# A change to a kernel

A Trainium2 kernel in Tile for eight cores. Each change is traced through the code before it is run; then its result is given, and at the end why.

## The inputs

From the reference program:

~~~python
kernel_name = 'mk_seq_preln_d1_jaxref_r8_18b121'
~~~

The reference program's inputs, by name, type and shape, before any split over the cores:

~~~text
L0_attn_x: bfloat16 [1, 2048, 128]
L0_attn_W_Q: bfloat16 [128, 128]
L0_attn_W_K: bfloat16 [128, 128]
L0_attn_W_V: bfloat16 [128, 128]
L0_attn_W_O: bfloat16 [128, 128]
L0_ffn_router_w: bfloat16 [32, 128]
L0_ffn_router_bias: bfloat16 [32]
L0_ffn_gate_w: bfloat16 [32, 128, 128]
L0_ffn_up_w: bfloat16 [32, 128, 128]
L0_ffn_down_w: bfloat16 [32, 128, 128]
L0_ffn_sgate_w: bfloat16 [512, 128]
L0_ffn_sup_w: bfloat16 [512, 128]
L0_ffn_sdown_w: bfloat16 [128, 512]
~~~

## The kernel

This version passes the check below. Parts that the changes do not touch are left out, as marked.

~~~python
import numpy as np
import ml_dtypes
from concourse import mybir, bass
AF = mybir.ActivationFunctionType
ALU = mybir.AluOpType
AX = mybir.AxisListType
BF = mybir.dt.bfloat16
F32 = mybir.dt.float32
I32 = mybir.dt.int32
N_CORES = 8
S = 2048
D = 128
NH = 16
DK = 8
E = 32
SCALE = float(1.0 / np.sqrt(np.float32(DK)))
EPS = 1e-5
MAGIC = float(0x5F3759DF)
NBF = ml_dtypes.bfloat16
def input_shard_spec():
    return {}
def _tables():
# ... lines 23 to 28 left out
    cosf = np.tile(cos, (NH, 1))
    sinf = np.tile(sin, (NH, 1))
# ... lines 31 to 34 left out
    mask = np.zeros((N_CORES, 128, 128), dtype=np.float32)
# ... lines 36 to 62 left out
THR = 255.5
G_BLOCKS = [[0, 1], [2, 3, 4, 5], [6, 7, 8, 9], [10, 11, 12, 13], [14, 15]]
TILES = {"A1": (0, 128), "A2": (128, 64), "B": (192, 64)}
def kernel(tc, ins, outs):
# ... lines 67 to 73 left out
    ins = {k: v[:] for k, v in ins.items()}
# ... lines 75 to 80 left out
    with (
        tc.tile_pool(name="cst", bufs=1) as cst,
        tc.tile_pool(name="wrk", bufs=2) as wrk,
        tc.tile_pool(name="pp", bufs=5) as ppool,
        tc.tile_pool(name="psS", bufs=2, space=bass.MemoryType.PSUM) as psS,
        tc.tile_pool(name="psM", bufs=2, space=bass.MemoryType.PSUM) as psM,
        tc.tile_pool(name="dr", bufs=2, space=bass.MemoryType.DRAM) as drp,
        tc.tile_pool(name="psO", bufs=2, space=bass.MemoryType.PSUM) as psO,
    ):
        def ps2():
            return psS.tile([128, 2, 512], F32, name="S", tag="S")
        def ps1():
            return psM.tile([128, 512], F32, name="M", tag="M")
        def ps1b():
            return psM.tile([128, 1024], BF, name="Mb", tag="M")
        xg = []
        for gi, bl in enumerate(G_BLOCKS):
            nb = len(bl) + (2 if gi == 0 else 0)
            xg.append(cst.tile([128, nb, D], BF, name=f"x{gi}"))
        c1 = cst.tile([128, 848], BF, name="c1")
        rqm = cst.tile([128, 640], BF, name="rqm")
        wqkv = cst.tile([128, 4, D], BF, name="wqkv")
# ... lines 103 to 117 left out
        mk = rqm[:, 512:640]
        rk = [c1[:, 336:848].rearrange("p (a n) -> p a n", a=2)]
        for gi, bl in enumerate(G_BLOCKS):
# ... lines 121 to 124 left out
            r = cst.tile([128, 2, n], BF, name=f"rk{gi}")
# ... lines 126 to 129 left out
        for nm, (q0, T) in TILES.items():
            if nm == "A1":
                xo[nm] = xg[0][:, 0, :]
            else:
                xt_ = cst.tile([T, D], BF, name="xo" + nm)
                nc.sync.dma_start(out=xt_[:], in_=xown[:, q0:q0 + T, :].rearrange("o p d -> p (o d)"))
                xo[nm] = xt_[:]
        rwl = cst.tile([32, D], BF, name="rwl")
        nc.sync.dma_start(out=rwl[:], in_=rw)
        rbb = cst.tile([128, E], BF, name="rbb")
        nc.sync.dma_start(out=rbb[:], in_=rb.unsqueeze(0).to_broadcast([128, E]))
        gT = cst.tile([128, E, 128], BF, name="gT")
        uT = cst.tile([128, E, 128], BF, name="uT")
        dT = cst.tile([128, E, 128], BF, name="dT")
        sgT = cst.tile([128, 4, 128], BF, name="sgT")
        suT = cst.tile([128, 4, 128], BF, name="suT")
        sdT = cst.tile([128, 4, 128], BF, name="sdT")
        def dma_t(dst, src2d):
            nc.sync.dma_start_transpose(out=dst.rearrange("p e f -> p (e f)").unsqueeze(1), in_=src2d)
# ... lines 149 to 156 left out
        for gi, bl in enumerate(G_BLOCKS):
            v = cst.tile([128, len(bl), NH, 9], BF, name=f"vaug{gi}")
            nc.gpsimd.memset(v[:, :, :, 8:9], 1.0)
            vaug.append(v)
        zz = cst.tile([128, 512], BF, name="zz")
        nc.vector.memset(zz[:], 0.0)
        ones = cst.tile([128, 128], BF, name="ones")
        nc.gpsimd.memset(ones[:], 1.0)
        epst = cst.tile([128, 1], F32, name="epst")
        nc.vector.memset(epst[:], EPS)
        sel = cst.tile([32, E, 128], BF, name="sel")
        hmx = cst.tile([128, NH, 128], BF, name="hmx", tag="hmx")
        nc.gpsimd.tensor_copy(out=hmx[:], in_=hm.unsqueeze(2).to_broadcast([128, NH, 128]))
        def newton_ops(src, n, tag, res):
            v = wrk.tile([128, n], F32, name="v" + tag)
            ib = wrk.tile([128, n], I32, name="ib" + tag)
            y0 = wrk.tile([128, n], F32, name="y0" + tag)
# ... lines 174 to 176 left out
            def it_ops(it, y):
                a = wrk.tile([128, n], F32, name=f"a{it}" + tag)
                b = wrk.tile([128, n], F32, name=f"b{it}" + tag)
                y2 = wrk.tile([128, n], F32, name=f"y{it + 1}" + tag)
                ops.append(lambda: nc.vector.tensor_tensor(out=a[:], in0=y[:], in1=y[:], op=ALU.mult))
                ops.append(lambda: nc.vector.scalar_tensor_tensor(out=b[:], in0=a[:], scalar=-0.5, in1=v[:], op0=ALU.mult, op1=ALU.mult))
                ops.append(lambda: nc.vector.scalar_tensor_tensor(out=y2[:], in0=b[:], scalar=1.5, in1=y[:], op0=ALU.add, op1=ALU.mult))
                return y2
# ... lines 185 to 187 left out
        def zip_ops(a, b):
            for i in range(max(len(a), len(b))):
                if i < len(b):
                    b[i]()
                if i < len(a):
                    a[i]()
        def stats(mv, st, xt, idx, off):
            for k, i in enumerate(idx):
                nc.vector.bn_stats(out=st[:, off + k, :], in_=xt[:, i, :])
            for k, i in enumerate(idx):
                nc.vector.bn_aggr(out=mv[:, off + k, :], in_=st[:, off + k, :])
        xn = {gi: cst.tile([128, len(bl) + (2 if gi == 0 else 0), D], BF, name=f"xn{gi}") for gi, bl in enumerate(G_BLOCKS)}
        def lnst(xt, idx, tag):
            n = len(idx)
            st = wrk.tile([128, n, 6], F32, name="st" + tag)
            mv = wrk.tile([128, n, 2], F32, name="mv" + tag)
            stats(mv, st, xt, idx, 0)
            return mv
        def lnsd(mv, n, tag):
            sd = wrk.tile([128, n], F32, name="sd" + tag)
            nc.scalar.activation(out=sd[:], in_=mv[:, :, 1], func=AF.Sqrt, bias=epst[:])
            return sd
        def lnap(gi, idx, mv, sd, tag):
            r = wrk.tile([128, len(idx)], F32, name="r" + tag)
            nc.vector.reciprocal(out=r[:], in_=sd[:])
            for k, i in enumerate(idx):
                nc.vector.tensor_scalar(out=xn[gi][:, i, :], in0=xg[gi][:, i, :], scalar1=mv[:, k, 0:1], scalar2=r[:, k:k + 1], op0=ALU.subtract, op1=ALU.mult)
        kT = [cst.tile([128, len(bl) * 128], BF, name=f"kT{gi}") for gi, bl in enumerate(G_BLOCKS)]
        qm = {nm: cst.tile([128, NH, T], BF, name="qm" + nm) for nm, (q0, T) in TILES.items()}
        wT = cst.tile([128, 6, D], BF, name="wT")
        warm = cst.tile([128, 1], F32, name="warm")
        def transp(gi, idx, xT, eng):
            pt = ps1b()
            for k, i in enumerate(idx):
                nc.tensor.transpose(pt[:, k * 128:(k + 1) * 128], xn[gi][:, i, :], ident)
            if eng == "act":
                nc.scalar.copy(out=xT[:], in_=pt[:, 0:len(idx) * 128])
            else:
                nc.vector.tensor_copy(out=xT[:], in_=pt[:, 0:len(idx) * 128])
        def proj_rope(lw, a, rhs, tab, n, tag):
            pk = ps1()
            nc.tensor.matmul(pk[:, 0:n], lhsT=wT[:, lw + a, :], rhs=rhs, start=True, stop=True)
            t = wrk.tile([128, n], BF, name=f"t{a}" + tag)
            nc.vector.tensor_tensor(out=t[:], in0=tab[:, a, :], in1=pk[:, 0:n], op=ALU.mult)
            return t
        def proj_v(gi, xk, eng):
            nb = len(G_BLOCKS[gi])
            pv = ps1()
            for i in range(nb):
                nc.tensor.matmul(pv[:, i * 128:(i + 1) * 128], lhsT=xk[:, i * 128:(i + 1) * 128], rhs=wT[:, 4, :], start=True, stop=True)
            dst = vaug[gi][:, :, :, 0:8].rearrange("p b h d -> p (b h) d")
            srcv = pv[:, 0:nb * 128].rearrange("p (bh d) -> p bh d", d=8)
            if eng == "act":
                nc.scalar.copy(out=dst, in_=srcv)
            else:
                nc.vector.tensor_copy(out=dst, in_=srcv)
        mvr = cst.tile([128, 10, 2], F32, name="mvr")
        str_ = cst.tile([128, 10, 6], F32, name="str")
        goff = {2: 0, 3: 4, 4: 8}
        yr = {}
        def stat_ops(gi):
            ops = []
            n = len(G_BLOCKS[gi])
            for i in range(n):
                ops.append(lambda i=i: nc.vector.bn_stats(out=str_[:, goff[gi] + i, :], in_=xg[gi][:, i, :]))
            for i in range(n):
                ops.append(lambda i=i: nc.vector.bn_aggr(out=mvr[:, goff[gi] + i, :], in_=str_[:, goff[gi] + i, :]))
            return ops
        def rest_ln():
            for f in stat_ops(2):
                f()
            yield 1
            zip_ops(newton_ops(mvr[:, 0:4, 1], 4, "a", yr), stat_ops(3) + stat_ops(4))
            ready.add(2)
            yield 8
            zip_ops(newton_ops(mvr[:, 4:10, 1], 6, "b", yr), [])
            ready.add(3)
            ready.add(4)
            yield 1
        ready = set()
        def xn_rest(gi):
            for i in range(len(G_BLOCKS[gi])):
                k = goff[gi] + i
                nc.vector.tensor_scalar(out=xn[gi][:, i, :], in0=xg[gi][:, i, :], scalar1=mvr[:, k, 0:1], scalar2=(yr["ya"][:, k:k + 1] if gi == 2 else yr["yb"][:, k - 4:k - 3]), op0=ALU.subtract, op1=ALU.mult)
        done_groups = set()
        def group(gi):
            nb = len(G_BLOCKS[gi])
            kn = nb * 128
            tag = f"g{kn}"
            xT = wrk.tile([128, kn], BF, name="xT" + tag)
            if gi > 1:
                while gi not in ready:
                    yield 1
                xn_rest(gi)
                yield 2
            transp(gi, range(nb), xT, "dve")
            yield 1
            t0 = proj_rope(0, 0, xT[:], rk[gi], kn, tag)
            yield 1
            t1 = proj_rope(0, 1, xT[:], rk[gi], kn, tag)
            (nc.vector if gi == 1 else nc.gpsimd).tensor_tensor(out=kT[gi][:], in0=t0[:], in1=t1[:], op=ALU.add)
            yield 1
            proj_v(gi, xT[:], "dve")
            done_groups.add(gi)
        def blk(j):
            for gi, bl in enumerate(G_BLOCKS):
                if j in bl:
                    return gi, bl.index(j)
        def o_alloc():
            o = psO.tile([128, 512], F32, name="O", tag="O")
            nc.tensor.matmul(o[:], lhsT=zz[:, 0:128], rhs=zz[:], start=True, stop=True, skip_group_check=True)
            return o
        ob_of = {}
        def items_of(nm, js):
            q0, T = TILES[nm]
            return [(j, max(0, 16 * j - q0), 16 * j >= q0) for j in js]
# ... lines 304 to 326 left out
        def emit_E(s):
            ps, tot = s
            pt = ppool.tile([128, 2, 512], BF, name="P", tag="P")
            nc.scalar.activation(out=pt[:, :, 0:tot], in_=ps[:, :, 0:tot], func=AF.Exp, scale=SCALE)
            return pt
        def emit_PV(u, pt):
            nm, js, half = u
            q0, T = TILES[nm]
            o, obase = ob_of[nm]
            for gl in range(2):
                g = half * 2 + gl
                off = 0
                for (j, qo, diag) in items_of(nm, js):
                    n = T - qo
                    gi, bi = blk(j)
                    for v in range(4):
                        h = 4 * g + v
                        nc.tensor.matmul(
                            o[32 * v:32 * v + 9, obase + g * T + qo:obase + (g + 1) * T],
                            lhsT=vaug[gi][:, bi, h, :],
                            rhs=pt[:, gl, off + v * n:off + (v + 1) * n],
                            start=False, stop=False, tile_position=(0, 32 * v), skip_group_check=True)
                    off += 4 * n
        ob = {nm: cst.tile([T, D], BF, name="ob" + nm) for nm, (q0, T) in TILES.items()}
        fpay = cst.tile([1, 32], BF, name="fpay")
        fall = cst.tile([1, N_CORES, 32], BF, name="fall")
        st_ = {}
        def chain(nm, wt, af, ab):
            q0, T = TILES[nm]
            o, obase = ob_of[nm]
            oT = wrk.tile([128, 4 * T], BF, name="oT" + nm)
            nc.vector.tensor_copy(out=oT[:], in_=o[:, obase:obase + 4 * T])
            yield wt[0]
            pt = ab()
            for g in range(4):
                nc.tensor.transpose(pt[0:T, g * 128:(g + 1) * 128], oT[:, g * T:(g + 1) * T], ident)
            pv = pt[0:T, 0:512].rearrange("p (h r) -> p h r", r=32)
            rs = wrk.tile([T, NH], F32, name="rs" + nm)
            nc.vector.reciprocal(out=rs[:], in_=pv[:, :, 8])
            at = wrk.tile([T, NH, DK], BF, name="at" + nm)
            nc.vector.tensor_tensor(out=at[:], in0=pv[:, :, 0:8], in1=rs[:].unsqueeze(2).to_broadcast([T, NH, DK]), op=ALU.mult)
            good = wrk.tile([T, NH], F32, name="good" + nm)
            nc.gpsimd.tensor_scalar(out=good[:], in0=rs[:], scalar1=1e-25, scalar2=None, op0=ALU.is_ge)
            good2 = wrk.tile([T, NH], F32, name="goodb" + nm)
            nc.gpsimd.tensor_scalar(out=good2[:], in0=rs[:], scalar1=1e20, scalar2=None, op0=ALU.is_le)
            okq = cst.tile([T, NH], BF, name="okq" + nm)
            nc.gpsimd.tensor_tensor(out=okq[:], in0=good[:], in1=good2[:], op=ALU.mult)
            okt[nm] = okq
            yield from chain_rest(nm, at, wt, af, ab)
        okt = {}
        def chain_rest(nm, at, wt, af, ab):
# ... lines 378 to 381 left out
            aT = wrk.tile([128, T], BF, name="aT" + nm)
# ... lines 383 to 386 left out
            x1 = wrk.tile([T, D], F32, name="x1" + nm)
            nc.vector.tensor_tensor(out=x1[:], in0=xo[nm], in1=py[0:T, 0:128], op=ALU.add)
            st1 = wrk.tile([T, 6], F32, name="st1" + nm)
            nc.vector.bn_stats(out=st1[:], in_=x1[:])
            mv = wrk.tile([T, 2], F32, name="mv1" + nm)
            nc.vector.bn_aggr(out=mv[:], in_=st1[:])
            v = wrk.tile([T, 1], F32, name="vc" + nm)
            nc.vector.tensor_scalar(out=v[:], in0=mv[:, 1:2], scalar1=EPS, scalar2=None, op0=ALU.add)
            ib = wrk.tile([T, 1], I32, name="ic" + nm)
            nc.vector.tensor_scalar(out=ib[:], in0=v[:].bitcast(I32), scalar1=1, scalar2=None, op0=ALU.logical_shift_right)
            y = wrk.tile([T, 1], F32, name="yc" + nm)
            nc.vector.tensor_scalar(out=y[:].bitcast(I32), in0=ib[:], scalar1=-1.0, scalar2=MAGIC, op0=ALU.mult, op1=ALU.add)
            for it, c in ((0, -3.0), (1, -12.0)):
                a = wrk.tile([T, 1], F32, name=f"ac{it}" + nm)
                nc.vector.scalar_tensor_tensor(out=a[:], in0=y[:], scalar=v[:], in1=y[:], op0=ALU.mult, op1=ALU.mult)
                z = wrk.tile([T, 1], F32, name=f"zc{it}" + nm)
                nc.vector.scalar_tensor_tensor(out=z[:], in0=a[:], scalar=c, in1=y[:], op0=ALU.add, op1=ALU.mult)
                y = z
            xnc = wrk.tile([T, D], BF, name="xnc" + nm)
# ... lines 406 to 409 left out
            x2T = wrk.tile([128, T], BF, name="x2T" + nm)
# ... lines 411 to 415 left out
            lg = wrk.tile([T, E], F32, name="lg" + nm)
            nc.vector.tensor_tensor(out=lg[:], in0=rbb[0:T, :], in1=pl[0:T, 0:E], op=ALU.add)
            nmx = wrk.tile([T, 1], F32, name="nm" + nm)
            mx = wrk.tile([T, 8], F32, name="mx" + nm)
            nc.vector.max(out=mx[:], in_=lg[:])
            pe = wrk.tile([T, E], F32, name="pe" + nm)
            zs = wrk.tile([T, 1], F32, name="zs" + nm)
            if nm == "B":
                nc.vector.tensor_scalar(out=nmx[:], in0=mx[:, 0:1], scalar1=-0.5, scalar2=None, op0=ALU.mult)
                th = wrk.tile([T, E], F32, name="th" + nm)
                yield wt[5]
                nc.scalar.activation(out=th[:], in_=lg[:], func=AF.Tanh, bias=nmx[:], scale=0.5)
                den = wrk.tile([T, E], F32, name="den" + nm)
                nc.vector.tensor_scalar(out=den[:], in0=th[:], scalar1=-1.0, scalar2=1.0, op0=ALU.mult, op1=ALU.add)
                nc.vector.reciprocal(out=den[:], in_=den[:])
                nc.vector.scalar_tensor_tensor(out=pe[:], in0=th[:], scalar=1.0, in1=den[:], op0=ALU.add, op1=ALU.mult, accum_out=zs[:])
# ... lines 432 to 435 left out
            pmk = wrk.tile([T, E], F32, name="pmk" + nm)
            s4 = wrk.tile([T, 1], F32, name="s4" + nm)
            nc.vector.scalar_tensor_tensor(out=pmk[:], in0=lg[:], scalar=mx[:, 3:4], in1=pe[:], op0=ALU.is_ge, op1=ALU.mult, accum_out=s4[:])
            dn = wrk.tile([T, 1], F32, name="dn" + nm)
            nc.vector.tensor_scalar(out=dn[:], in0=zs[:], scalar1=1e-12, scalar2=s4[:], op0=ALU.mult, op1=ALU.max)
            rd = wrk.tile([T, 1], F32, name="rd" + nm)
            nc.vector.reciprocal(out=rd[:], in_=dn[:])
            wg = wrk.tile([T, E], BF, name="wg" + nm)
# ... lines 444 to 447 left out
            wgT = wrk.tile([32, T], BF, name="wgT" + nm)
# ... lines 449 to 452 left out
            wd = drp.tile([E, T], BF, name="wd" + nm)
            nc.sync.dma_start(out=wd[:], in_=wgT[:])
            xw = cst.tile([128, E, T], BF, name="xw" + nm)
            wb = cst.tile([128, E, T], BF, name="wb" + nm, tag="wb" + nm)
            for hf in range(2):
                es = slice(hf * 16, hf * 16 + 16)
                nc.sync.dma_start(out=wb[:, es, :].rearrange("p e n -> p (e n)"), in_=wd[es, :].rearrange("e n -> (e n)").unsqueeze(0).to_broadcast([128, 16 * T]))
            yield 6
            for q in range(4):
                es = slice(q * 8, q * 8 + 8)
                eng = nc.gpsimd if q == 3 else nc.vector
                eng.tensor_tensor(out=xw[:, es, :], in0=x2T[:].unsqueeze(1).to_broadcast([128, 8, T]), in1=wb[:, es, :], op=ALU.mult)
            xwd[nm] = xw
        xwd = {}
        LST = [("s", e) for e in range(4)] + [("r", e) for e in range(E)]
        def wof(it):
            kind, e = it
            return (gT[:, e, :], uT[:, e, :], dT[:, e, :]) if kind == "r" else (sgT[:, e, :], suT[:, e, :], sdT[:, e, :])
        yac = {}
        def down(hh, sub):
            off = 0
            for nm, k in sub:
                T = TILES[nm][1]
                nc.tensor.matmul(yac[nm], lhsT=hh[:, off:off + T], rhs=wof(LST[k])[2], start=False, stop=False, skip_group_check=True)
                off += T
                if k == 35:
                    nc.vector.tensor_tensor(out=ob[nm][0:T, :], in0=st_[nm][0][:], in1=yac[nm], op=ALU.add)
        def pack(ents, width):
            res, cur, w = [], [], 0
            for nm, k in ents:
                T = TILES[nm][1]
                if w + T > width:
                    res.append(cur)
                    cur, w = [], 0
                cur.append((nm, k))
                w += T
            if cur:
                res.append(cur)
            return res
        sgof = {}
        def gate(pair, name):
            pg = ps2().rearrange("p a b -> p (a b)")
            off = 0
            sg = wrk.tile([128, 1024], BF, name="sgp", bufs=6)
            for nm, k in pair:
                T = TILES[nm][1]
                nc.tensor.matmul(pg[:, off:off + T], lhsT=wof(LST[k])[0], rhs=st_[nm][1][:], start=True, stop=True)
                sgof[(nm, k)] = (sg, off)
                off += T
            nc.scalar.activation(out=sg[:, 0:off], in_=pg[:, 0:off], func=AF.Silu)
        def up(ch, mode, raw=False):
            pu = ps1()
            off = 0
            for nm, k in ch:
                T = TILES[nm][1]
                kind, e = LST[k]
                ur = xwd[nm][:, e, :] if kind == "r" and not raw else st_[nm][1][:]
                nc.tensor.matmul(pu[:, off:off + T], lhsT=wof(LST[k])[1], rhs=ur, start=True, stop=True)
                off += T
            sg, so = sgof[ch[0]]
            hh = cst.tile([128, 512], BF, name=f"tB{ch[0][1]}") if raw else wrk.tile([128, 512], BF, name="hh", bufs=6)
            if mode == "pool":
                uu = wrk.tile([128, 512], BF, name="uu", bufs=3)
                nc.scalar.copy(out=uu[:, 0:off], in_=pu[:, 0:off])
                nc.gpsimd.tensor_tensor(out=hh[:, 0:off], in0=sg[:, so:so + off], in1=uu[:, 0:off], op=ALU.mult)
            else:
                nc.vector.tensor_tensor(out=hh[:, 0:off], in0=sg[:, so:so + off], in1=pu[:, 0:off], op=ALU.mult)
            return hh, ch
        def weight_b(e0, n):
            T = 64
            x1, x2T, wgT = st_["B"]
            if "B" not in xwd:
                xwd["B"] = cst.tile([128, E, T], BF, name="xwB")
            pb = psO.tile([128, 512], F32, name="O", tag="O")
            for k in range(n):
                nc.tensor.matmul(pb[:, k * T:(k + 1) * T], lhsT=sel[:, e0 + k, :], rhs=wgT[:], start=True, stop=True)
            wb = wrk.tile([128, 512], BF, name="wbB", bufs=3)
            nc.scalar.copy(out=wb[:, 0:n * T], in_=pb[:, 0:n * T])
            nc.vector.tensor_tensor(out=xwd["B"][:, e0:e0 + n, :], in0=x2T[:].unsqueeze(1).to_broadcast([128, n, T]), in1=wb[:, 0:n * T].rearrange("p (e n) -> p e n", n=T), op=ALU.mult)
        every = {}
        ov = outs[0][:][0].rearrange("(i c) d -> i c d", c=N_CORES)
        def send(nms):
            shared = []
            for nm in nms:
                q0, T = TILES[nm]
                every[nm] = cst.tile([T, N_CORES, D], BF, name="ev" + nm)
                shared.append(every[nm][:])
            with tc.collective(replica_groups=[list(range(N_CORES))], shared_outs=shared, sems=len(nms)) as cc:
                for i, nm in enumerate(nms):
                    cc.remote_dma_broadcast_einops(every[nm][:], ob[nm][:], remote_sem=cc.sems[i], repeat="R p f -> S p R f")
                for i, nm in enumerate(nms):
                    cc.wait_inc(cc.sems[i], 16, acquire=[every[nm][:]])
            for nm in nms:
                q0, T = TILES[nm]
                nc.sync.dma_start(out=ov[q0:q0 + T], in_=every[nm][:])
        def local_flag():
            pf = ps1()
            for i, nm in enumerate(("A1", "A2", "B")):
                T = TILES[nm][1]
                nc.tensor.matmul(pf[:, 0:NH], lhsT=ones[0:T, :], rhs=okt[nm][:], start=(i == 0), stop=(i == 2))
            nc.vector.tensor_scalar(out=fpay[:, 0:NH], in0=pf[0:1, 0:NH], scalar1=THR, scalar2=None, op0=ALU.is_ge)
            nc.vector.tensor_scalar(out=fpay[:, NH:32], in0=pf[0:1, 0:NH], scalar1=THR, scalar2=None, op0=ALU.is_ge)
            with tc.collective(replica_groups=[list(range(N_CORES))], shared_outs=[fall[:]], sems=1) as cc:
                cc.remote_dma_broadcast_einops(fall[:], fpay[:], remote_sem=cc.sems[0], repeat="R p f -> S p R f")
                cc.wait_inc(cc.sems[0], 16, acquire=[fall[:]])
        def exact_attention(nm, mcol, pos):
            q0, T = TILES[nm]
            p0 = q0 % 128
            kidx = wrk.tile([T, S], F32, name="xs", bufs=1)
            nc.sync.dma_start(out=kidx[:], in_=kidx_d.to_broadcast([T, S]))
            mask = cst.tile([T, S], F32, name="xmask", tag="wbA1")
            nc.vector.tensor_scalar(out=mask[:], in0=kidx[:], scalar1=pos[0:T, mcol:mcol + 1], scalar2=-1e30, op0=ALU.is_gt, op1=ALU.mult)
            at = wrk.tile([T, NH, DK], BF, name="at" + nm)
            for h in range(NH):
                sm = wrk.tile([T, S], F32, name="xs", bufs=1)
# ... lines 568 to 573 left out
                nb = wrk.tile([T, 1], F32, name="xnb")
                nc.vector.tensor_reduce(out=nb[:], in_=sm[:], axis=AX.X, op=ALU.max)
                nb2 = wrk.tile([T, 1], F32, name="xnb2")
                nc.vector.tensor_scalar(out=nb2[:], in0=nb[:], scalar1=-SCALE, scalar2=None, op0=ALU.mult)
                pe = cst.tile([T, S], BF, name="xp", tag="hmx")
                zs = wrk.tile([T, 1], F32, name="xz")
                nc.scalar.activation(out=pe[:], in_=sm[:], func=AF.Exp, scale=SCALE, bias=nb2[:], accum_out=zs[:])
                rz = wrk.tile([T, 1], F32, name="xrz")
                nc.vector.reciprocal(out=rz[:], in_=zs[:])
                pT = wrk.tile([128, 16, T], BF, name="xpT", bufs=1)
# ... lines 584 to 588 left out
                po = psO.tile([128, 512], F32, name="O", tag="O")
# ... lines 590 to 594 left out
        def fallback():
            pos = wrk.tile([128, 3], F32, name="xpos", bufs=1)
# ... lines 597 to 599 left out
            for nm, mcol in (("A1", 0), ("A2", 1), ("B", 2)):
                T = TILES[nm][1]
# ... lines 602 to 608 left out
            for e0 in range(0, E, 8):
                weight_b(e0, 8)
            for nm in ("A1", "A2", "B"):
                for pr_ in pack([(nm, k) for k in range(36)], 1024):
                    gate(pr_, "x")
                    for ch in pack(pr_, 512):
                        down(*up(ch, "dve"))
            send(["A1", "A2", "B"])
        rwT = cst.tile([128, E], BF, name="rwT")
        def warm_pe(o, n, w=512):
            for _ in range(n):
                nc.tensor.matmul(o[:, 0:w], lhsT=zz[:, 0:128], rhs=zz[:, 0:w], start=False, stop=False, skip_group_check=True)
        EN = mybir.EngineType
        with tc.manual_schedule(engines={EN.PE, EN.Activation, EN.DVE}):
# ... lines 623 to 636 left out
            xTk = wrk.tile([128, 256], BF, name="xTk")
# ... lines 638 to 649 left out
            xTq = wrk.tile([128, 256], BF, name="xTq")
# ... lines 651 to 662 left out
            qT = wrk.tile([128, 256], BF, name="qT")
            nc.vector.tensor_tensor(out=qT[:], in0=tq0[:], in1=tq1[:], op=ALU.add)
            def q_heads(nm, h0, h1):
                q0, T = TILES[nm]
                nc.vector.tensor_tensor(out=qm[nm][:, h0:h1, :], in0=qT[:, q0:q0 + T].unsqueeze(1).to_broadcast([128, h1 - h0, T]), in1=hmx[:, h0:h1, 0:T], op=ALU.mult)
# ... lines 668 to 670 left out
            def U(nm, js):
                us.append((nm, js, 0))
                us.append((nm, js, 1))
# ... lines 674 to 678 left out
            N = len(us)
# ... lines 680 to 682 left out
            S_ = {0: emit_S(us[0]), 1: emit_S(us[1])}
# ... lines 684 to 687 left out
            q_heads("B", 0, 16)
            def rwprep():
                p = ps1()
                nc.tensor.matmul(p[:, 0:E], lhsT=rwl[:], rhs=c1[0:32, 0:32], start=True, stop=True)
                nc.vector.tensor_copy(out=rwT[:], in_=p[:, 0:E])
                nc.gpsimd.tensor_copy(out=sel[:], in_=pm[0:32, 0:32].unsqueeze(2).to_broadcast([32, E, 128]))
                yield 1
            fill = []
            def run_fill():
                for f in list(fill):
                    if f[1] > 0:
                        f[1] -= 1
                    if f[1] == 0:
                        try:
                            f[1] = next(f[0])
                        except StopIteration:
                            fill.remove(f)
            def start(g):
                fill.append([g, 0])
            at = {0: [run_order], 1: [rest_ln()], 5: [group(2)], 14: [group(3), rwprep()], 20: [group(4)]}
            W = (2, 2, 1, 4, 1, 2, 2)
            for u in range(N):
# ... lines 710 to 720 left out
                for nm in ("A1", "A2"):
                    if last[nm] == u:
                        start(chain(nm, W, ps1, ps1b))
        with tc.manual_schedule(engines={EN.PE, EN.Activation}):
# ... lines 725 to 728 left out
            def bf():
                return psO.tile([128, 512], F32, name="O", tag="O")
            def bb():
                return psO.tile([128, 1024], BF, name="Ob", tag="O")
            cb = chain("B", (1, 2, 1, 5, 1, 1, 3), bf, bb)
            start(cb)
            run_fill()
            ents = [("A1", k) for k in range(36)] + [("A2", k) for k in range(36)]
            pairs = pack(ents, 1024)
            entb = [("B", k) for k in range(36)]
            pb_ = pack(entb, 1024)
            lag = []
            def push(h):
                lag.append(h)
                if len(lag) > 2:
                    down(*lag.pop(0))
            prs = {nm: pack([(nm, k) for k in range(36)], 1024) for nm in ("A1", "A2", "B")}
            prs["B"] = [[("B", k) for k in range(0, 4)] + [("B", k) for k in range(4, 12)], [("B", k) for k in range(12, 28)], [("B", k) for k in range(28, 36)]]
            work = [("A1", p_) for p_ in prs["A1"]]
            rest = [("A2", p_) for p_ in prs["A2"]]
            tB = {}
            ci = 0
            added = False
            def next_pair():
                nonlocal added
                if not added and "B" in st_:
                    work[:0] = [("B", p_) for p_ in prs["B"]]
                    added = True
                if not work and rest:
                    work.extend(rest)
                    rest.clear()
                return work.pop(0) if work else None
            cur = next_pair()
            gate(cur[1], "a")
            while cur:
                nx = next_pair()
                if nx:
                    gate(nx[1], "a")
                if cur[0] == "B":
                    p_ = cur[1]
                    chs = [p_[0:4], p_[4:12]] if p_[0][1] == 0 else pack(p_, 512)
                else:
                    chs = pack(cur[1], 512)
                for ch in chs:
                    run_fill()
                    mode = "pool" if ci % 3 == 1 else "dve"
                    ci += 1
                    if cur[0] == "B":
                        hh, _ = up(ch, mode, raw=True)
                        if ch[0][1] == 0:
                            push((hh, ch))
                        else:
                            tB[ch[0][1]] = (hh, ch)
                    else:
                        push(up(ch, mode))
                cur = nx
                if cur is None:
                    cur = next_pair()
                    if cur:
                        gate(cur[1], "a")
            while fill:
                run_fill()
            wgT = st_["B"][2]
            for half in range(2):
                pb = ps2()
                for k in range(16):
                    nc.tensor.matmul(pb[:, k // 8, (k % 8) * 64:(k % 8 + 1) * 64], lhsT=sel[:, 16 * half + k, :], rhs=wgT[:], start=True, stop=True)
                for q in range(2):
                    t_, ch = tB[4 + 16 * half + 8 * q]
                    hh = wrk.tile([128, 512], BF, name="hh", bufs=6)
                    if q == 1:
                        wb = wrk.tile([128, 512], BF, name="wbB", bufs=3)
                        nc.scalar.copy(out=wb[:], in_=pb[:, q, :])
                        nc.vector.tensor_tensor(out=hh[:], in0=t_[:], in1=wb[:], op=ALU.mult)
                    else:
                        nc.vector.tensor_tensor(out=hh[:], in0=t_[:], in1=pb[:, q, :], op=ALU.mult)
                    push((hh, ch))
            local_flag()
            while lag:
                down(*lag.pop(0))
        send(["A1", "A2", "B"])
        fl = wrk.tile([128, 1], I32, name="flag")
# ... lines 811 to 815 left out
~~~

## The check

Each version is built for the chip and then run in the instruction-level simulator with its race detector on. The run must end, and the outputs must be finite and agree with the reference within bounds. A version can fail by a data race, a semaphore race, a deadlock, NaN or inf, wrong values, a read of memory that it has not written, or a refusal by the build. The simulator fills memory that was never written with NaN and refuses most reads of bytes that still belong to an earlier tile. Tile gives a tile its slot at its first write; tiles of one tag take their slots in the order in which the code first writes them, while other ready work may be reordered; a deadlock over slots is found when the kernel is built. The race detector takes semaphore waits and drains, with what follows from them, as order. Queue order serves between TensorE's matmuls and transposes, except in the row-tile case below; on another engine it does not order a compute instruction's write after an earlier compute instruction's read, whatever the distance. It also counts as data races, when nothing orders them, two engines on one PSUM bank and 32-partition quadrant, reads included; two matmuls from different row tiles of one tiling mode into one bank and quadrant; and two Pool instructions in which different Q7 cores both read or both write the same 16 partitions, the cores being counted from each operand's start partition. A wait on an engine's compute instruction covers its earlier compute instructions. Most reads of SBUF or PSUM bytes last written under another tensor's name are refused, padding included.

## Change 1, to the kernel above

~~~diff
--- before.py
+++ after.py
@@ -392,15 +392,19 @@
             nc.vector.bn_aggr(out=mv[:], in_=st1[:])
             v = wrk.tile([T, 1], F32, name="vc" + nm)
             nc.vector.tensor_scalar(out=v[:], in0=mv[:, 1:2], scalar1=EPS, scalar2=None, op0=ALU.add)
+            hook()
             ib = wrk.tile([T, 1], I32, name="ic" + nm)
             nc.vector.tensor_scalar(out=ib[:], in0=v[:].bitcast(I32), scalar1=1, scalar2=None, op0=ALU.logical_shift_right)
             y = wrk.tile([T, 1], F32, name="yc" + nm)
             nc.vector.tensor_scalar(out=y[:].bitcast(I32), in0=ib[:], scalar1=-1.0, scalar2=MAGIC, op0=ALU.mult, op1=ALU.add)
+            hook()
             for it, c in ((0, -3.0), (1, -12.0)):
                 a = wrk.tile([T, 1], F32, name=f"ac{it}" + nm)
                 nc.vector.scalar_tensor_tensor(out=a[:], in0=y[:], scalar=v[:], in1=y[:], op0=ALU.mult, op1=ALU.mult)
+                hook()
                 z = wrk.tile([T, 1], F32, name=f"zc{it}" + nm)
                 nc.vector.scalar_tensor_tensor(out=z[:], in0=a[:], scalar=c, in1=y[:], op0=ALU.add, op1=ALU.mult)
+                hook()
                 y = z
             xnc = wrk.tile([T, D], BF, name="xnc" + nm)
             nc.vector.tensor_scalar(out=xnc[:], in0=x1[:], scalar1=mv[:, 0:1], scalar2=y[:], op0=ALU.subtract, op1=ALU.mult)
@@ -415,9 +419,11 @@
             nc.tensor.matmul(pl[0:T, 0:E], lhsT=x2T[:], rhs=rwT[:], start=True, stop=True)
             lg = wrk.tile([T, E], F32, name="lg" + nm)
             nc.vector.tensor_tensor(out=lg[:], in0=rbb[0:T, :], in1=pl[0:T, 0:E], op=ALU.add)
+            hook()
             nmx = wrk.tile([T, 1], F32, name="nm" + nm)
             mx = wrk.tile([T, 8], F32, name="mx" + nm)
             nc.vector.max(out=mx[:], in_=lg[:])
+            hook()
             pe = wrk.tile([T, E], F32, name="pe" + nm)
             zs = wrk.tile([T, 1], F32, name="zs" + nm)
             if nm == "B":
@@ -427,7 +433,9 @@
                 nc.scalar.activation(out=th[:], in_=lg[:], func=AF.Tanh, bias=nmx[:], scale=0.5)
                 den = wrk.tile([T, E], F32, name="den" + nm)
                 nc.vector.tensor_scalar(out=den[:], in0=th[:], scalar1=-1.0, scalar2=1.0, op0=ALU.mult, op1=ALU.add)
+                hook()
                 nc.vector.reciprocal(out=den[:], in_=den[:])
+                hook()
                 nc.vector.scalar_tensor_tensor(out=pe[:], in0=th[:], scalar=1.0, in1=den[:], op0=ALU.add, op1=ALU.mult, accum_out=zs[:])
             else:
                 nc.vector.tensor_scalar(out=nmx[:], in0=mx[:, 0:1], scalar1=-1.0, scalar2=None, op0=ALU.mult)
@@ -436,10 +444,13 @@
             pmk = wrk.tile([T, E], F32, name="pmk" + nm)
             s4 = wrk.tile([T, 1], F32, name="s4" + nm)
             nc.vector.scalar_tensor_tensor(out=pmk[:], in0=lg[:], scalar=mx[:, 3:4], in1=pe[:], op0=ALU.is_ge, op1=ALU.mult, accum_out=s4[:])
+            hook()
             dn = wrk.tile([T, 1], F32, name="dn" + nm)
             nc.vector.tensor_scalar(out=dn[:], in0=zs[:], scalar1=1e-12, scalar2=s4[:], op0=ALU.mult, op1=ALU.max)
+            hook()
             rd = wrk.tile([T, 1], F32, name="rd" + nm)
             nc.vector.reciprocal(out=rd[:], in_=dn[:])
+            hook()
             wg = wrk.tile([T, E], BF, name="wg" + nm)
             nc.vector.tensor_scalar(out=wg[:], in0=pmk[:], scalar1=rd[:], scalar2=None, op0=ALU.mult)
             yield wt[6]
@@ -452,83 +463,97 @@
                 return
             wd = drp.tile([E, T], BF, name="wd" + nm)
             nc.sync.dma_start(out=wd[:], in_=wgT[:])
-            xw = cst.tile([128, E, T], BF, name="xw" + nm)
-            wb = cst.tile([128, E, T], BF, name="wb" + nm, tag="wb" + nm)
+            wb = cst.tile([128, E * T], BF, name="wb" + nm, tag="wb" + nm)
             for hf in range(2):
-                es = slice(hf * 16, hf * 16 + 16)
-                nc.sync.dma_start(out=wb[:, es, :].rearrange("p e n -> p (e n)"), in_=wd[es, :].rearrange("e n -> (e n)").unsqueeze(0).to_broadcast([128, 16 * T]))
-            yield 6
-            for q in range(4):
-                es = slice(q * 8, q * 8 + 8)
-                eng = nc.gpsimd if q == 3 else nc.vector
-                eng.tensor_tensor(out=xw[:, es, :], in0=x2T[:].unsqueeze(1).to_broadcast([128, 8, T]), in1=wb[:, es, :], op=ALU.mult)
-            xwd[nm] = xw
-        xwd = {}
+                nc.sync.dma_start(out=wb[:, hf * 16 * T:(hf + 1) * 16 * T], in_=wd[hf * 16:hf * 16 + 16, :].rearrange("e n -> (e n)").unsqueeze(0).to_broadcast([128, 16 * T]))
+            wbS[nm] = wb
+        wbS = {}
+        dq = []
+        def hook():
+            if dq:
+                dq.pop(0)()
         LST = [("s", e) for e in range(4)] + [("r", e) for e in range(E)]
         def wof(it):
             kind, e = it
             return (gT[:, e, :], uT[:, e, :], dT[:, e, :]) if kind == "r" else (sgT[:, e, :], suT[:, e, :], sdT[:, e, :])
         yac = {}
-        def down(hh, sub):
+        CH = {"A1": [(k, k + 4) for k in range(0, 36, 4)]}
+        CH["A2"] = CH["B"] = [(0, 4), (4, 12), (12, 20), (20, 28), (28, 36)]
+        sgof = {}
+        uA1 = cst.tile([128, 36 * 128], BF, name="uA1")
+        def pairs_of(nm):
+            c = CH[nm]
+            return [(nm, c[i:i + 2]) for i in range(0, len(c), 2)]
+        def gate(pair):
+            nm, chs = pair
+            T = TILES[nm][1]
+            pg = ps2().rearrange("p a b -> p (a b)")
+            sg = wrk.tile([128, 1024], BF, name="sgp", bufs=6)
             off = 0
-            for nm, k in sub:
-                T = TILES[nm][1]
-                nc.tensor.matmul(yac[nm], lhsT=hh[:, off:off + T], rhs=wof(LST[k])[2], start=False, stop=False, skip_group_check=True)
-                off += T
-                if k == 35:
-                    nc.vector.tensor_tensor(out=ob[nm][0:T, :], in0=st_[nm][0][:], in1=yac[nm], op=ALU.add)
-        def pack(ents, width):
-            res, cur, w = [], [], 0
-            for nm, k in ents:
-                T = TILES[nm][1]
-                if w + T > width:
-                    res.append(cur)
-                    cur, w = [], 0
-                cur.append((nm, k))
-                w += T
-            if cur:
-                res.append(cur)
-            return res
-        sgof = {}
-        def gate(pair, name):
-            pg = ps2().rearrange("p a b -> p (a b)")
-            off = 0
-            sg = wrk.tile([128, 1024], BF, name="sgp", bufs=6)
-            for nm, k in pair:
-                T = TILES[nm][1]
-                nc.tensor.matmul(pg[:, off:off + T], lhsT=wof(LST[k])[0], rhs=st_[nm][1][:], start=True, stop=True)
-                sgof[(nm, k)] = (sg, off)
-                off += T
+            for (k0, k1) in chs:
+                sgof[(nm, k0)] = sg[:, off:off + (k1 - k0) * T]
+                for k in range(k0, k1):
+                    nc.tensor.matmul(pg[:, off:off + T], lhsT=wof(LST[k])[0], rhs=st_[nm][1][:], start=True, stop=True)
+                    off += T
             nc.scalar.activation(out=sg[:, 0:off], in_=pg[:, 0:off], func=AF.Silu)
-        def up(ch, mode, raw=False):
+        def ups(nm, k0, k1):
+            T = TILES[nm][1]
             pu = ps1()
-            off = 0
-            for nm, k in ch:
-                T = TILES[nm][1]
-                kind, e = LST[k]
-                ur = xwd[nm][:, e, :] if kind == "r" and not raw else st_[nm][1][:]
-                nc.tensor.matmul(pu[:, off:off + T], lhsT=wof(LST[k])[1], rhs=ur, start=True, stop=True)
-                off += T
-            sg, so = sgof[ch[0]]
-            hh = cst.tile([128, 512], BF, name=f"tB{ch[0][1]}") if raw else wrk.tile([128, 512], BF, name="hh", bufs=6)
-            if mode == "pool":
-                uu = wrk.tile([128, 512], BF, name="uu", bufs=3)
-                nc.scalar.copy(out=uu[:, 0:off], in_=pu[:, 0:off])
-                nc.gpsimd.tensor_tensor(out=hh[:, 0:off], in0=sg[:, so:so + off], in1=uu[:, 0:off], op=ALU.mult)
-            else:
-                nc.vector.tensor_tensor(out=hh[:, 0:off], in0=sg[:, so:so + off], in1=pu[:, 0:off], op=ALU.mult)
-            return hh, ch
-        def weight_b(e0, n):
-            T = 64
-            x1, x2T, wgT = st_["B"]
-            if "B" not in xwd:
-                xwd["B"] = cst.tile([128, E, T], BF, name="xwB")
-            pb = psO.tile([128, 512], F32, name="O", tag="O")
-            for k in range(n):
-                nc.tensor.matmul(pb[:, k * T:(k + 1) * T], lhsT=sel[:, e0 + k, :], rhs=wgT[:], start=True, stop=True)
-            wb = wrk.tile([128, 512], BF, name="wbB", bufs=3)
-            nc.scalar.copy(out=wb[:, 0:n * T], in_=pb[:, 0:n * T])
-            nc.vector.tensor_tensor(out=xwd["B"][:, e0:e0 + n, :], in0=x2T[:].unsqueeze(1).to_broadcast([128, n, T]), in1=wb[:, 0:n * T].rearrange("p (e n) -> p e n", n=T), op=ALU.mult)
+            for k in range(k0, k1):
+                nc.tensor.matmul(pu[:, (k - k0) * T:(k - k0 + 1) * T], lhsT=wof(LST[k])[1], rhs=st_[nm][1][:], start=True, stop=True)
+            return pu[:, 0:(k1 - k0) * T]
+        def ups_a1():
+            while "A1" not in st_:
+                yield 1
+            for (k0, k1) in CH["A1"]:
+                pu = ups("A1", k0, k1)
+                nc.vector.tensor_copy(out=uA1[:, k0 * 128:k1 * 128], in_=pu)
+                yield 1
+        class Chunk:
+            def __init__(self, nm, k0, k1, pool):
+                self.nm, self.k0, self.k1, self.pool = nm, k0, k1, pool
+                self.T = TILES[nm][1]
+                self.w = (k1 - k0) * self.T
+                self.shared = k0 == 0
+            def U(self):
+                if self.nm == "A1":
+                    self.u = uA1[:, self.k0 * 128:self.k1 * 128]
+                    self.pool = False
+                    return
+                self.u = ups(self.nm, self.k0, self.k1)
+                if self.pool:
+                    uu = wrk.tile([128, 512], BF, name="uu", bufs=3)
+                    nc.scalar.copy(out=uu[:, 0:self.w], in_=self.u)
+                    self.u = uu[:, 0:self.w]
+            def mk(self, name, bufs):
+                return wrk.tile([128, 512], BF, name=name, bufs=bufs)[:, 0:self.w]
+            def Tm(self):
+                if self.shared:
+                    self.hh = self.t = self.mk("hh", 6)
+                elif self.nm == "B":
+                    self.t = cst.tile([128, 512], BF, name=f"tB{self.k0}")[:]
+                else:
+                    self.t = self.mk("tt", 5)
+                eng = nc.gpsimd if self.pool else nc.vector
+                eng.tensor_tensor(out=self.t, in0=sgof[(self.nm, self.k0)], in1=self.u, op=ALU.mult)
+            def H(self, wb=None, eng=None):
+                if self.shared:
+                    return
+                if wb is None:
+                    wb = wbS[self.nm][:, (self.k0 - 4) * self.T:(self.k1 - 4) * self.T]
+                self.hh = self.mk("hh", 6)
+                (eng or nc.vector).tensor_tensor(out=self.hh, in0=self.t, in1=wb, op=ALU.mult)
+            def Dn(self):
+                for k in range(self.k0, self.k1):
+                    T = self.T
+                    nc.tensor.matmul(yac[self.nm], lhsT=self.hh[:, (k - self.k0) * T:(k - self.k0 + 1) * T], rhs=wof(LST[k])[2], start=False, stop=False, skip_group_check=True)
+                if self.k1 == 36:
+                    nc.vector.tensor_tensor(out=ob[self.nm][:], in0=st_[self.nm][0][:], in1=yac[self.nm], op=ALU.add)
+        def wide_b(half):
+            pb = ps2()
+            for k in range(16):
+                nc.tensor.matmul(pb[:, k // 8, (k % 8) * 64:(k % 8 + 1) * 64], lhsT=sel[:, 16 * half + k, :], rhs=st_["B"][2][:], start=True, stop=True)
+            return pb
         every = {}
         ov = outs[0][:][0].rearrange("(i c) d -> i c d", c=N_CORES)
         def send(nms):
@@ -606,13 +631,28 @@
             yac["A1"] = yb[0:128, 0:128]
             yac["A2"] = yb[0:64, 128:256]
             yac["B"] = yb[0:64, 256:384]
-            for e0 in range(0, E, 8):
-                weight_b(e0, 8)
             for nm in ("A1", "A2", "B"):
-                for pr_ in pack([(nm, k) for k in range(36)], 1024):
-                    gate(pr_, "x")
-                    for ch in pack(pr_, 512):
-                        down(*up(ch, "dve"))
+                cs = {}
+                if nm == "A1":
+                    for _ in ups_a1():
+                        pass
+                for pr_ in pairs_of(nm):
+                    gate(pr_)
+                    for (k0, k1) in pr_[1]:
+                        cs[k0] = c = Chunk(nm, k0, k1, False)
+                        c.U()
+                        c.Tm()
+                        if nm != "B":
+                            c.H()
+                            c.Dn()
+                if nm == "B":
+                    cs[0].Dn()
+                    for half in range(2):
+                        pb = wide_b(half)
+                        for q in range(2):
+                            c = cs[4 + 16 * half + 8 * q]
+                            c.H(wb=pb[:, q, :])
+                            c.Dn()
             send(["A1", "A2", "B"])
         rwT = cst.tile([128, E], BF, name="rwT")
         def warm_pe(o, n, w=512):
@@ -704,8 +744,9 @@
                             fill.remove(f)
             def start(g):
                 fill.append([g, 0])
-            at = {0: [run_order], 1: [rest_ln()], 5: [group(2)], 14: [group(3), rwprep()], 20: [group(4)]}
+            at = {0: [run_order], 1: [rest_ln()], 5: [group(2)], 14: [group(3), rwprep()], 20: [group(4)], 22: [ups_a1()]}
             W = (2, 2, 1, 4, 1, 2, 2)
+            W1 = (1, 1, 1, 4, 1, 2, 2)
             for u in range(N):
                 for g in at.get(u, []):
                     start(g)
@@ -720,8 +761,8 @@
                 emit_PV(us[u], pt)
                 for nm in ("A1", "A2"):
                     if last[nm] == u:
-                        start(chain(nm, W, ps1, ps1b))
-        with tc.manual_schedule(engines={EN.PE, EN.Activation}):
+                        start(chain(nm, W1 if nm == "A1" else W, ps1, ps1b))
+        with tc.manual_schedule(engines={EN.PE, EN.Activation, EN.DVE}):
             ybank = o_alloc()
             yac["A1"] = ybank[0:128, 0:128]
             yac["A2"] = ybank[0:64, 128:256]
@@ -730,82 +771,93 @@
                 return psO.tile([128, 512], F32, name="O", tag="O")
             def bb():
                 return psO.tile([128, 1024], BF, name="Ob", tag="O")
-            cb = chain("B", (1, 2, 1, 5, 1, 1, 3), bf, bb)
-            start(cb)
-            run_fill()
-            ents = [("A1", k) for k in range(36)] + [("A2", k) for k in range(36)]
-            pairs = pack(ents, 1024)
-            entb = [("B", k) for k in range(36)]
-            pb_ = pack(entb, 1024)
-            lag = []
-            def push(h):
-                lag.append(h)
-                if len(lag) > 2:
-                    down(*lag.pop(0))
-            prs = {nm: pack([(nm, k) for k in range(36)], 1024) for nm in ("A1", "A2", "B")}
-            prs["B"] = [[("B", k) for k in range(0, 4)] + [("B", k) for k in range(4, 12)], [("B", k) for k in range(12, 28)], [("B", k) for k in range(28, 36)]]
-            work = [("A1", p_) for p_ in prs["A1"]]
-            rest = [("A2", p_) for p_ in prs["A2"]]
-            tB = {}
-            ci = 0
+            start(chain("B", (1, 2, 1, 4, 1, 1, 2), bf, bb))
+            work = pairs_of("A1")
+            rest = pairs_of("A2")
             added = False
             def next_pair():
                 nonlocal added
                 if not added and "B" in st_:
-                    work[:0] = [("B", p_) for p_ in prs["B"]]
+                    work[:0] = pairs_of("B")
                     added = True
                 if not work and rest:
                     work.extend(rest)
                     rest.clear()
                 return work.pop(0) if work else None
+            def flush():
+                while dq:
+                    dq.pop(0)()
+            hist = []
+            fin = []
+            cB = {}
+            flagged = False
+            ci = 0
+            hci = 0
+            def step(c):
+                nonlocal flagged, hci
+                n = len(hist)
+                if n >= 1 and hist[n - 1] is not None:
+                    p_ = hist[n - 1]
+                    if p_.pool:
+                        p_.Tm()
+                    else:
+                        dq.append(p_.Tm)
+                    hook()
+                if n >= 4 and hist[n - 4] is not None:
+                    p_ = hist[n - 4]
+                    if p_.nm != "B":
+                        hci += 1
+                        if hci % 3 == 0:
+                            p_.H(eng=nc.gpsimd)
+                        else:
+                            dq.append(p_.H)
+                run_fill()
+                flush()
+                if c is not None:
+                    c.U()
+                if n >= 6 and hist[n - 6] is not None:
+                    p_ = hist[n - 6]
+                    if p_.nm != "B" or p_.shared:
+                        p_.Dn()
+                if not flagged and "B" in st_:
+                    flagged = True
+                    local_flag()
+                hist.append(c)
             cur = next_pair()
-            gate(cur[1], "a")
+            gate(cur)
             while cur:
                 nx = next_pair()
                 if nx:
-                    gate(nx[1], "a")
-                if cur[0] == "B":
-                    p_ = cur[1]
-                    chs = [p_[0:4], p_[4:12]] if p_[0][1] == 0 else pack(p_, 512)
-                else:
-                    chs = pack(cur[1], 512)
-                for ch in chs:
-                    run_fill()
-                    mode = "pool" if ci % 3 == 1 else "dve"
+                    gate(nx)
+                for (k0, k1) in cur[1]:
+                    c = Chunk(cur[0], k0, k1, ci % 2 == 1)
                     ci += 1
                     if cur[0] == "B":
-                        hh, _ = up(ch, mode, raw=True)
-                        if ch[0][1] == 0:
-                            push((hh, ch))
-                        else:
-                            tB[ch[0][1]] = (hh, ch)
-                    else:
-                        push(up(ch, mode))
+                        cB[k0] = c
+                    step(c)
                 cur = nx
                 if cur is None:
                     cur = next_pair()
                     if cur:
-                        gate(cur[1], "a")
+                        gate(cur)
+            for i in range(6):
+                step(None)
             while fill:
                 run_fill()
-            wgT = st_["B"][2]
+            pbs = [wide_b(0), wide_b(1)]
+            order = []
             for half in range(2):
-                pb = ps2()
-                for k in range(16):
-                    nc.tensor.matmul(pb[:, k // 8, (k % 8) * 64:(k % 8 + 1) * 64], lhsT=sel[:, 16 * half + k, :], rhs=wgT[:], start=True, stop=True)
                 for q in range(2):
-                    t_, ch = tB[4 + 16 * half + 8 * q]
-                    hh = wrk.tile([128, 512], BF, name="hh", bufs=6)
+                    c = cB[4 + 16 * half + 8 * q]
                     if q == 1:
-                        wb = wrk.tile([128, 512], BF, name="wbB", bufs=3)
-                        nc.scalar.copy(out=wb[:], in_=pb[:, q, :])
-                        nc.vector.tensor_tensor(out=hh[:], in0=t_[:], in1=wb[:], op=ALU.mult)
+                        wb = wrk.tile([128, 512], BF, name="wbB", bufs=2)
+                        nc.scalar.copy(out=wb[:], in_=pbs[half][:, q, :])
+                        c.H(wb=wb[:])
                     else:
-                        nc.vector.tensor_tensor(out=hh[:], in0=t_[:], in1=pb[:, q, :], op=ALU.mult)
-                    push((hh, ch))
-            local_flag()
-            while lag:
-                down(*lag.pop(0))
+                        c.H(wb=pbs[half][:, q, :])
+                    order.append(c)
+            for c in order:
+                c.Dn()
         send(["A1", "A2", "B"])
         fl = wrk.tile([128, 1], I32, name="flag")
         nc.vector.tensor_reduce(out=fl[0:1, :], in_=fall[:].rearrange("p r o -> p (r o)"), axis=AX.X, op=ALU.min)
~~~

### Trace

1. Hunks in order.
- `chain_rest` gains `hook()` calls between DVE instructions.
- The tail of `chain_rest`: `xw` and its four multiplies go; `wb` (cst, tag `"wb" + nm`, [128, E*T]) stays and is handed out as `wbS[nm] = wb`.
- `down`/`pack`/`up`/`weight_b` become `Chunk`, `ups`, `ups_a1`, `wide_b`, with new tiles `uA1` [128, 4608] bf16, `tt` (5 bufs) and tags hh, uu, sgp, M, S.
- The fallback loop uses `Chunk`.
- The schedule starts `ups_a1()` at u=22, and A1 uses `W1`.
- The second manual block adds DVE; it uses `step`, `dq`, an early `local_flag`, and a tail with two `wide_b`.

2. Hooks: what can they pop? `dq` is empty in the first block and in fallback. In `step`, `dq` was flushed in the previous trip, so `hook()` pops the one `p_.Tm` just appended. Only an `H` can then sit in `dq` while `run_fill()` runs, and `flush()` empties it. Those closures allocate only hh/tt tiles. `hook` is a kernel local bound before any chain runs, which closes the name question.

3. Shapes of gate and ups. A1 has 9 chunks of 4*128=512 columns; pairs are 1024 and a last 512. A2/B chunks are 256, 512, 512, 512, 512; pairs are 768, 1024, 512. Each matmul writes 64 or 128 columns at a multiple of its width, so none crosses column 512 of the two-bank `pg`. `ups` fills at most one bank. Each of these matmuls has start=True and none accumulates, so the cleared bits do not matter.

4. Is `uA1` written before it is read? `gate(cur)` already needs `st_["A1"]`, so by step 0 `ups_a1` is past its wait. It yields 1, so each `run_fill()` writes one chunk until all are written: at least 0:512 is written by the end of step 0, step 1 reads chunk 0 in `Tm`, step 2 reads chunk 1 (written by step 1 at latest), and step 9 reads chunk 8 (written by step 8). B chunks in between only add trips. The read trails the write on every trip.

5. PSUM tag M, 2 slots, main path. `pu` of chunk n stays open until `Tm` at step n+1, which comes before `run_fill()`; pool chunks are copied out by ACT at once. `ups_a1` evacuates with `nc.vector.tensor_copy(out=uA1[...` directly. `local_flag` takes one slot while at most `pu` of the current chunk holds the other, if the chain of A2 is over by then. No cycle appears in the printed lines; the part of `chain_rest` holding tiles over a yield is left out.

6. Rotating SBUF tags in the main path.
- `tt`: written at n-1, read at n-4, so four are alive of 5.
- `hh`: H at n-4, Dn at n-6, so about three plus up to two early shared ones, of 6.
- `sgp`: about three of 6.
- Tail: four `H` before the first `Dn`, four hh of 6, the older ones having been drained by the six `step(None)`.

These fit.

7. Pool operands: `Tm` on gpsimd reads `uu` and `sg`, both SBUF; `H(eng=nc.gpsimd)` reads `t` and `wb`, both SBUF. The PSUM page of the Trainium skill bars GpSimd from PSUM, and no PSUM operand reaches it, since A1 sets `self.pool = False` and others copy through `uu`. In the tail, ACT reads `pbs[half][:, q, :]` for q=1 and DVE for q=0: one is bank 1 of the tile, the other bank 0, so no bank is shared.

8. The moved read: `wb`. Before, `wb` was read inside `chain_rest` itself (`in1=wb[:, es, :]` into `xw`), so its last reader came before that call ended. Now the reader is `H`: `wb = wbS[self.nm][:, (self.k0 - 4) * self.T:...`. In the main path this only lengthens its life. But the tag is shared: `mask = cst.tile([T, S], F32, name="xmask", tag="wbA1")`, with cst at bufs=1. So who takes that one slot, and in which order, in `fallback`?

9. Fallback by hand. `for nm, mcol in (("A1", 0), ("A2", 1), ("B", 2)):` has its body partly left out (602 to 608). The printed use of `st_[nm]` afterwards, and `at` being made per tile, mean that `exact_attention` and `chain_rest` run there for each nm. Slot wbA1 is then written in code order:
- trip A1: xmask(A1), then `wb` of A1 by the two DMAs;
- trip A2: xmask(A2), by `nc.vector.tensor_scalar(out=mask[:] ...`;
- trip B: xmask(B).

After the loop: `ups_a1()`, `gate`, `Tm`, `H`, and `H` for A1 chunks k0=4..32 reads `wb` of A1. So xmask(A2) cannot take the slot until the last `H` of A1 has read `wb`, and that `H` stands later in the code.

10. Can the scheduler simply run the A1 `H` early, since the fallback is outside the manual blocks? `H` needs `self.t`, which needs `sg` and `uA1`. `uA1` comes from `pu = ps1()`, tag M. `chain_rest` for A2 and B takes its PSUM tiles through `af`/`ab` (`py`, `pl`), written earlier in the code; the main path passes ps1 and ps1b for A2, while the fallback's arguments are left out. If they are of tag M (or S), then in tag order they come first, and they depend on `at` of A2, hence on sm of A2, which needs `mask` of A2.

11. Does the cycle need that unseen argument? Each fallback `gate` takes `wrk.tile(... name="sgp", bufs=6)` and `ps2()`, tag S; M and S are the only printed helpers besides the O tag for PSUM work in this path. The scores of `exact_attention` (568 to 573, left out) must come out of PSUM in one of three tags, and `po` takes O. The `sm` tiles, tag "xs", bufs=1, are masked per head. With scores in S or M, or the chain in M, the A1 `gate` or `ups` tile stands behind an A2 tile that waits for xmask(A2). The cycle is: xmask(A2) waits for release of `wb`(A1); that waits for `H`(A1); that waits for `t`, thus for `pg` and `pu`; those wait in tag order behind A2's tiles; those wait for xmask(A2).

12. Is the fallback reached by the build even if the flag never takes it at run time? The function is emitted at the end of the kernel as code (811 to 815 partly left out, after `fl` is reduced), and instructions under a runtime branch are still scheduled and given slots. A cycle over slots is found at that point, whatever the data. Tag `wbA2` is not shared with xmask, and B returns before `wb`, so A1 alone closes the loop.

13. Weighing. Main-path indices, slots, banks and operands close. The fault is the late read of `wbS["A1"]` over a one-slot tag that `xmask` needs again for A2 and B. It is met at build time, before any simulated access, so it ranks ahead of everything else. The doubt is in left-out fallback lines. The forecast is a slot deadlock reported when the kernel is built.

Verdict before the run: it deadlocks (chance of passing: 10 in 100).

### Result

The version deadlocked.

~~~text
concourse.bass_interp.DeadlockException: Deadlock detected!
Tile S_3477 (needed by I-3478, InstMatmult from kernel.py::597) is waiting for a slot of tag 'S' (without tag= or offset=, a tile's tag is its name) of pool 'psS' (bufs=2); all of that tag's slots are held by S_3404, S_3414.
Tile xmask_3400 (needed by I-3401, InstTensorScalarPtr from kernel.py::589) is waiting for a slot of tag 'wbA1' of pool 'cst' (bufs=1); all of that tag's slots are held by wbA1_3395.
If the tiles on a line above must be live at the same time, raise bufs= for their tag or give some of them another tag.
Core 0, ins I-3413, InstTensorTensor from kernel.py::598 deadlocked waiting for instruction I-3401, InstTensorScalarPtr from kernel.py::589 to complete in instruction I-3413
Core 0, ins I-3423, InstTensorTensor from kernel.py::598 deadlocked waiting for instruction I-3401, InstTensorScalarPtr from kernel.py::589 to complete in instruction I-3423
Core 0, ins I-3425, InstTensorReduce from kernel.py::600 deadlocked waiting for instruction I-3413, InstTensorTensor from kernel.py::598 to complete in instruction I-3425
Core 0, ins I-3425, InstTensorReduce from kernel.py::600 deadlocked waiting for instruction I-3423, InstTensorTensor from kernel.py::598 to complete in instruction I-3425
Core 0, ins I-3427, InstTensorScalarPtr from kernel.py::602 deadlocked waiting for instruction I-3425, InstTensorReduce from kernel.py::600 to complete in instruction I-3427
Core 0, ins I-3430, InstActivation from kernel.py::605 deadlocked waiting for instruction I-3413, InstTensorTensor from kernel.py::598 to complete in instruction I-3430
Core 0, ins I-3430, InstActivation from kernel.py::605 deadlocked waiting for instruction I-3423, InstTensorTensor from kernel.py::598 to complete in instruction I-3430
Core 0, ins I-3430, InstActivation from kernel.py::605 deadlocked waiting for instruction I-3427, InstTensorScalarPtr from kernel.py::602 to complete in instruction I-3430
[cut]
~~~

## Trying a fix

Steps 8 to 11 found this. The slot of wbA1_3395 is wanted by xmask_3400 (I-3401, line 589). S_3404 and S_3414 hold tag S, so S_3477 (I-3478, line 597) waits. The repair needs a mask slot whose earlier tiles have no reader later in the code.

~~~diff
--- before.py
+++ after.py
@@ -481,5 +481,5 @@
         CH["A2"] = CH["B"] = [(0, 4), (4, 12), (12, 20), (20, 28), (28, 36)]
         sgof = {}
-        uA1 = cst.tile([128, 36 * 128], BF, name="uA1")
+        uA = {}
         def pairs_of(nm):
             c = CH[nm]
@@ -504,9 +504,11 @@
             return pu[:, 0:(k1 - k0) * T]
         def ups_a1():
+            ua = cst.tile([128, 36 * 128], BF, name="uA1", tag="uA1")
+            uA["A1"] = ua
             while "A1" not in st_:
                 yield 1
             for (k0, k1) in CH["A1"]:
                 pu = ups("A1", k0, k1)
-                nc.vector.tensor_copy(out=uA1[:, k0 * 128:k1 * 128], in_=pu)
+                nc.vector.tensor_copy(out=ua[:, k0 * 128:k1 * 128], in_=pu)
                 yield 1
         class Chunk:
@@ -518,5 +520,5 @@
             def U(self):
                 if self.nm == "A1":
-                    self.u = uA1[:, self.k0 * 128:self.k1 * 128]
+                    self.u = uA["A1"][:, self.k0 * 128:self.k1 * 128]
                     self.pool = False
                     return
@@ -586,5 +588,5 @@
             kidx = wrk.tile([T, S], F32, name="xs", bufs=1)
             nc.sync.dma_start(out=kidx[:], in_=kidx_d.to_broadcast([T, S]))
-            mask = cst.tile([T, S], F32, name="xmask", tag="wbA1")
+            mask = cst.tile([T, S], F32, name="xmask", tag="uA1")
             nc.vector.tensor_scalar(out=mask[:], in0=kidx[:], scalar1=pos[0:T, mcol:mcol + 1], scalar2=-1e30, op0=ALU.is_gt, op1=ALU.mult)
             at = wrk.tile([T, NH, DK], BF, name="at" + nm)
~~~

Tag uA1 now serves the main tile, three masks, then a fresh fallback tile, each with its last reader before the next writer in the code. The masks need 8192 bytes per partition and the slot has 9216, so no space is added. The kept wb tile no longer blocks a mask. The build stopped before simulation, so a hidden race or slot fault in the new schedule remains the main risk. Chance of passing: 77 in 100.

The patched version passed the check.

The run confirms that moving `xmask` off `wbA1` removes the deadlock and shows no second fault; the patched version was not run on a chip. The patch cures the fault and keeps the change whole. The masks now wait for the main path's last use of `uA1`, and the fallback's A1 `ups` copies wait for the last read of B's mask. That every mask read ends inside its own trip is likely, resting partly on left-out lines.

## Why change 1 failed

The rule is the check's: Tile gives a tile its slot at its first write, in code order within a tag, so the reader that frees a slot must not itself wait, through data or behind tiles of another tag, for the tile that wants it. Here the reader is the `H` of A1: its `gate` takes a tile of tag S behind A2's score tiles, and these wait for `xmask_3400`, which wants the slot of `wbA1_3395`. Before the change, `chain_rest` read `wb` into `xw` in the same call, ahead of A2's mask in the code, and that kept the order free of a cycle.

On a chip. The build stops while the instructions are being ordered, so no program exists and nothing reaches a chip.

The trace in hindsight. The forecast of the trace reached the true cause: steps 8, 9 and 11 decided it, by following the later reader of `wb` to the shared one-slot tag and then to its own PSUM tiles behind those of A2.

Step 2 is false in "Those closures allocate only hh/tt tiles": a queued `Tm` of a non-shared B chunk allocates `cst.tile([128, 512], BF, name=f"tB{self.k0}")`. The conclusion there does not depend on it.

Step 11 left the scores' tag open, since those lines are left out; the message shows S. Step 12 rested on left-out lines for how the fallback is entered; the message confirms that its tiles take part in the build's ordering. Whether the chain's tiles in the fallback use M stays open and is not needed.

The patched version also bears out the main-path steps 4 to 7 as far as the simulator tests them, which the deadlock had kept from being run.

To carry over. When a change moves the last read of a tile to later code, look for every tile that borrows its tag, and check whether the new reader waits for the borrower, through data or through the slots of another tag.
